# Per-tile reload of the borrowed gate and up weight columns: cast once to an internal DRAM copy, then reloaded from the Activation queue

A Trainium2 kernel in raw Bass, reviewed for correctness before it was run.

## The reference

~~~python
import numpy as np
import jax
import jax.numpy as jnp
def _softmax(x, axis=-1):
    return jax.nn.softmax(x, axis=axis)
def _gelu(x):
    return jax.nn.gelu(x, approximate=True)
def _silu(x):
    return jax.nn.silu(x)
def _sigmoid(x):
    return jax.nn.sigmoid(x)
def _layernorm(x, axis=-1, eps=1e-05):
    m = jnp.mean(x, axis=axis, keepdims=True)
    v = jnp.var(x, axis=axis, keepdims=True)
    return (x - m) / jnp.sqrt(v + eps)
def _scatter_add(tgt, idx, src, axis=0):
    return tgt.at[idx].add(src)
def _segment_sum(src, seg, n):
    return jax.ops.segment_sum(src, seg, n)
kernel_name = 'mk_seq_postln_d1_jaxref_r4_a609ce'
def setup_inputs(seed: int=0):
    np.random.seed(seed)
    _w = jnp.asarray
    def _L0_attn_setup():
        import jax, jax.numpy as jnp
        import numpy as np
        EMB = 512
        HEADS = 16
        HEAD_DIM = EMB // HEADS
        MIN_WINDOW = 64
        MAX_WINDOW = 64
        ROPE_BASE = 10000.0
        def _rotate_half(t):
            x1 = t[..., ::2]
            x2 = t[..., 1::2]
            return jnp.stack((-x2, x1), axis=-1).reshape(t.shape)
        def _rope_tables(seq_len, dtype):
            inv_freq = 1.0 / ROPE_BASE ** (jnp.arange(0, HEAD_DIM, 2, dtype=jnp.float32) / HEAD_DIM)
            pos = jnp.arange(seq_len, dtype=jnp.float32)
            freqs = jnp.outer(pos, inv_freq)
            emb = jnp.concatenate([freqs, freqs], axis=-1)
            return (jnp.cos(emb)[None, None].astype(dtype), jnp.sin(emb)[None, None].astype(dtype))
        def _forward(x, w_qkv, w_out, w_c1, w_c2):
            B, S, _ = x.shape
            scale = HEAD_DIM ** (-0.5)
            qkv = x @ w_qkv.T
            qkv = qkv.reshape(B, S, 3, HEADS, HEAD_DIM).transpose(2, 0, 3, 1, 4)
            q, k, v = (qkv[0], qkv[1], qkv[2])
            cos, sin = _rope_tables(S, x.dtype)
            q = q * cos + _rotate_half(q) * sin
            k = k * cos + _rotate_half(k) * sin
            scores = jnp.einsum('bhqd,bhkd->bhqk', q, k) * scale
            var = jnp.var(x.reshape(B, -1), axis=1, ddof=1)
            var_norm = jax.nn.sigmoid(var * 10.0 - 5.0)
            x_mean = x.mean(axis=1)
            hidden = jax.nn.silu(x_mean @ w_c1.T)
            learned = jax.nn.sigmoid(hidden @ w_c2.T)[:, 0]
            complexity = (var_norm + learned) / 2.0
            window_f = MIN_WINDOW + complexity * (MAX_WINDOW - MIN_WINDOW)
            window = window_f.mean().astype(jnp.int32)
            window = jnp.maximum(jnp.minimum(window, S), MIN_WINDOW)
            pos = jnp.arange(S)
            rel = pos[:, None] - pos[None, :]
            keep = (rel >= 0) & (rel < window)
            scores = jnp.where(keep[None, None], scores, -jnp.inf)
            attn = jax.nn.softmax(scores, axis=-1)
            out = jnp.einsum('bhqk,bhkd->bhqd', attn, v)
            out = out.transpose(0, 2, 1, 3).reshape(B, S, EMB)
            return out @ w_out.T
        key = jax.random.key(seed)
        ks = jax.random.split(key, 5)
        B, S = (2, 512)
        x = jax.random.normal(ks[0], (B, S, EMB), dtype=jnp.float32)
        w_qkv = jax.random.normal(ks[1], (3 * EMB, EMB), dtype=jnp.float32) * EMB ** (-0.5)
        w_out = jax.random.normal(ks[2], (EMB, EMB), dtype=jnp.float32) * EMB ** (-0.5)
        w_c1 = jax.random.normal(ks[3], (EMB // 4, EMB), dtype=jnp.float32) * 0.1 * EMB ** (-0.5)
        w_c2 = jax.random.normal(ks[4], (1, EMB // 4), dtype=jnp.float32) * 0.1 * (EMB // 4) ** (-0.5)
        return {'x': x, 'w_qkv': w_qkv, 'w_out': w_out, 'w_c1': w_c1, 'w_c2': w_c2}
    _L0_attn_in = _L0_attn_setup()
    def _L0_ffn_setup():
        import jax, jax.numpy as jnp
        import numpy as np
        HIDDEN = 512
        INTER = 2048
        B, S = (4, 256)
        def _qmatmul(x, w_int8, scale):
            y = jnp.einsum('bsh,ho->bso', x, w_int8.astype(x.dtype))
            return y * scale
        key = jax.random.key(seed)
        ks = jax.random.split(key, 7)
        x = jax.random.normal(ks[0], (B, S, HIDDEN), dtype=jnp.float32)
        w_gate = jax.random.randint(ks[1], (HIDDEN, INTER), -128, 128, dtype=jnp.int32).astype(jnp.int8)
        w_up = jax.random.randint(ks[2], (HIDDEN, INTER), -128, 128, dtype=jnp.int32).astype(jnp.int8)
        w_down = jax.random.randint(ks[3], (INTER, HIDDEN), -128, 128, dtype=jnp.int32).astype(jnp.int8)
        s_gate = jax.random.uniform(ks[4], (INTER,), dtype=jnp.float32) * 0.02 + 0.001
        s_up = jax.random.uniform(ks[5], (INTER,), dtype=jnp.float32) * 0.02 + 0.001
        s_down = jax.random.uniform(ks[6], (HIDDEN,), dtype=jnp.float32) * 0.02 + 0.001
        return {'x': x, 'w_gate': w_gate, 'w_up': w_up, 'w_down': w_down, 's_gate': s_gate, 's_up': s_up, 's_down': s_down}
    _L0_ffn_in = _L0_ffn_setup()
    _d = {'L0_attn_x': _L0_attn_in['x'], 'L0_attn_w_qkv': _L0_attn_in['w_qkv'], 'L0_attn_w_out': _L0_attn_in['w_out'], 'L0_attn_w_c1': _L0_attn_in['w_c1'], 'L0_attn_w_c2': _L0_attn_in['w_c2'], 'L0_ffn_w_gate': _L0_ffn_in['w_gate'], 'L0_ffn_w_up': _L0_ffn_in['w_up'], 'L0_ffn_w_down': _L0_ffn_in['w_down'], 'L0_ffn_s_gate': _L0_ffn_in['s_gate'], 'L0_ffn_s_up': _L0_ffn_in['s_up'], 'L0_ffn_s_down': _L0_ffn_in['s_down']}
    _x0 = _d['L0_attn_x']
    _d['L0_attn_x'] = jax.random.normal(jax.random.fold_in(jax.random.key(seed), 1), (1, 4096, 512), dtype=_x0.dtype)
    del _x0
    return _d
def reference(L0_attn_x, L0_attn_w_qkv, L0_attn_w_out, L0_attn_w_c1, L0_attn_w_c2, L0_ffn_w_gate, L0_ffn_w_up, L0_ffn_w_down, L0_ffn_s_gate, L0_ffn_s_up, L0_ffn_s_down):
    def _L0_attn_ref(x, w_qkv, w_out, w_c1, w_c2):
        import jax, jax.numpy as jnp
        import numpy as np
        EMB = 512
        HEADS = 16
        HEAD_DIM = EMB // HEADS
        MIN_WINDOW = 64
        MAX_WINDOW = 64
        ROPE_BASE = 10000.0
        def _rotate_half(t):
            x1 = t[..., ::2]
            x2 = t[..., 1::2]
            return jnp.stack((-x2, x1), axis=-1).reshape(t.shape)
        def _rope_tables(seq_len, dtype):
            inv_freq = 1.0 / ROPE_BASE ** (jnp.arange(0, HEAD_DIM, 2, dtype=jnp.float32) / HEAD_DIM)
            pos = jnp.arange(seq_len, dtype=jnp.float32)
            freqs = jnp.outer(pos, inv_freq)
            emb = jnp.concatenate([freqs, freqs], axis=-1)
            return (jnp.cos(emb)[None, None].astype(dtype), jnp.sin(emb)[None, None].astype(dtype))
        def _forward(x, w_qkv, w_out, w_c1, w_c2):
            B, S, _ = x.shape
            scale = HEAD_DIM ** (-0.5)
            qkv = x @ w_qkv.T
            qkv = qkv.reshape(B, S, 3, HEADS, HEAD_DIM).transpose(2, 0, 3, 1, 4)
            q, k, v = (qkv[0], qkv[1], qkv[2])
            cos, sin = _rope_tables(S, x.dtype)
            q = q * cos + _rotate_half(q) * sin
            k = k * cos + _rotate_half(k) * sin
            scores = jnp.einsum('bhqd,bhkd->bhqk', q, k) * scale
            var = jnp.var(x.reshape(B, -1), axis=1, ddof=1)
            var_norm = jax.nn.sigmoid(var * 10.0 - 5.0)
            x_mean = x.mean(axis=1)
            hidden = jax.nn.silu(x_mean @ w_c1.T)
            learned = jax.nn.sigmoid(hidden @ w_c2.T)[:, 0]
            complexity = (var_norm + learned) / 2.0
            window_f = MIN_WINDOW + complexity * (MAX_WINDOW - MIN_WINDOW)
            window = window_f.mean().astype(jnp.int32)
            window = jnp.maximum(jnp.minimum(window, S), MIN_WINDOW)
            pos = jnp.arange(S)
            rel = pos[:, None] - pos[None, :]
            keep = (rel >= 0) & (rel < window)
            scores = jnp.where(keep[None, None], scores, -jnp.inf)
            attn = jax.nn.softmax(scores, axis=-1)
            out = jnp.einsum('bhqk,bhkd->bhqd', attn, v)
            out = out.transpose(0, 2, 1, 3).reshape(B, S, EMB)
            return out @ w_out.T
        return _forward(x, w_qkv, w_out, w_c1, w_c2)
    def _L0_ffn_ref(x, w_gate, w_up, w_down, s_gate, s_up, s_down):
        import jax, jax.numpy as jnp
        import numpy as np
        HIDDEN = 512
        INTER = 2048
        B, S = (4, 256)
        def _qmatmul(x, w_int8, scale):
            y = jnp.einsum('bsh,ho->bso', x, w_int8.astype(x.dtype))
            return y * scale
        gate = jax.nn.silu(_qmatmul(x, w_gate, s_gate))
        up = _qmatmul(x, w_up, s_up)
        fuse = gate * up
        return _qmatmul(fuse, w_down, s_down)
    x = L0_attn_x
    x = _layernorm(x + _L0_attn_ref(x, L0_attn_w_qkv, L0_attn_w_out, L0_attn_w_c1, L0_attn_w_c2), axis=-1)
    x = _layernorm(x + _L0_ffn_ref(x, L0_ffn_w_gate, L0_ffn_w_up, L0_ffn_w_down, L0_ffn_s_gate, L0_ffn_s_up, L0_ffn_s_down), axis=-1)
    return x
_drawn_inputs = setup_inputs
def setup_inputs(seed=0):
    import zlib
    import numpy as np
    out = dict(_drawn_inputs(seed))
    spreads = {}
    factors = {}
    for name, (base, spread) in spreads.items():
        noise = np.random.default_rng([zlib.crc32(name.encode()), seed]).standard_normal(out[name].shape)
        drawn = base * np.exp(spread * noise) if base else spread * noise
        out[name] = jnp.asarray(drawn.astype(out[name].dtype))
    for name, factor in factors.items():
        out[name] = (out[name] * factor).astype(out[name].dtype)
    return out
~~~

## The kernel before

This version passed the check below.

Parts that the change does not touch are left out, as marked.

~~~python
from contextlib import ExitStack
import concourse.bass as bass
from concourse import mybir
F32 = mybir.dt.float32
F16 = mybir.dt.float16
BF16 = mybir.dt.bfloat16
I32 = mybir.dt.int32
ALU = mybir.AluOpType
ACT = mybir.ActivationFunctionType
AX = mybir.AxisListType
P = 128
EMB = 512
HEADS = 16
HEAD_DIM = EMB // HEADS
HALF = HEAD_DIM // 2
WINDOW = 64
REACH = WINDOW + 32
INTER = 2048
EPS = 1e-5
SCALE = float(HEAD_DIM) ** -0.5
KC = EMB // P
TILE = 512
NB = TILE // P
HG = 4
NG = HEADS // HG
STEPS = NB * NG
X1_SCALE = 2.0 ** 10
PROB_BITS = 14
MASKED = -(2.0 ** 120)
EXPONENT_BITS = 0x7F800000
assert STEPS == INTER // P and WINDOW * 2 == P
def done(kind, instruction, steps=1):
    instruction.then_inc(kind[0], steps)
def wait(kind, eng, tile, n):
    sem, per_tile = kind
    value = tile * per_tile + (n + 1)
    if isinstance(value, int) and value <= 0:
        return
    eng.wait_ge(sem, value)
def free_view(ap, dims, offset=0):
    return bass.AP(ap.tensor, ap.offset + offset, [list(ap.ap[0])] + [list(d) for d in dims])
def build(nc, x, xT, w_qkvT, w_outT, w_gate, w_up, w_down, s_gate, s_up, s_down, rope, mask_mid, mask_first, unit,
          out):
    I8 = mybir.dt.int8
    w_gate, w_up, w_down = (w.bitcast(I8) for w in (w_gate, w_up, w_down))
    S = x.shape[0]
    NT = S // TILE
    ctx = ExitStack()
    with ctx:
        def sb(name, shape, dt):
            return ctx.enter_context(nc.sbuf_tensor(name, shape, dt))
        def sem(name):
            return ctx.enter_context(nc.semaphore(name))
        wqkv = sb("wqkv", [P, KC, 3 * EMB], F32)
        w_sums = sb("w_sums", [P, 3, KC // 2, EMB], F32)
        wout = sb("wout", [P, KC, EMB], F32)
        wg = sb("wg", [P, KC, INTER], F16)
        wu = sb("wu", [P, KC, INTER], F16)
        wd = sb("wd", [P, STEPS, EMB], F16)
        mask_tile = sb("mask_tile", [P, P], BF16)
        mask_start = sb("mask_start", [P, P], BF16)
# ... lines 62 to 80 left out
        tables = sb("tables", [P, NB, 4, HALF], F32)
        qkT = sb("qkT", [P, 2 * NB + 1, HEADS, P], F16)
        v_own = sb("v_own", [P, NB, HEADS, 2, HEAD_DIM], F16)
        v_cross = sb("v_cross", [P, NB + 1, HEADS, 2, HEAD_DIM], F16)
        probs = sb("probs", [P, 2, HG, P], F32)
        row_sum = sb("row_sum", [P, 2, HG], F32)
# ... lines 87 to 90 left out
        x1 = sb("x1", [P, NB, EMB], F32)
        x1T = sb("x1T", [P, 2, KC, TILE], F16)
        fuse = sb("fuse", [P, STEPS, 2, TILE], F16)
        ffn_tmp = sb("ffn_tmp", [P, 2, TILE], F32)
        y = sb("y", [P, 2, EMB], F32)
# ... lines 96 to 108 left out
        ROPE_AT, SPLIT_AT = 8, (4, 12)
# ... lines 110 to 116 left out
        def halves(rows):
            return rows.bitcast(F16).rearrange("p (z h c) -> p z h c", z=2, h=HG)
        xT_slots = [halves(xT_sb[:, i, :, :].rearrange("p k t -> p (k t)")) for i in range(NB)]
        y_slots = [halves(y[:, i, :]) for i in range(2)]
        first_split = [wu[:, i // 2, (i % 2) * 2 * HG * P:(i % 2 + 1) * 2 * HG * P]
                       .rearrange("p (z h c) -> p z h c", z=2, h=HG) for i in range(2 * KC)]
        FIRST_SPLIT = len(first_split)
        wd_slots = [halves(wd[:, 2 * i:2 * i + 2, :].rearrange("p s n -> p (s n)").bitcast(F32)) for i in range(NB)]
        wg_slots = [wg[:, i, 0:2 * HG * P].rearrange("p (z h c) -> p z h c", z=2, h=HG) for i in range(KC)]
        first_probsT = wg_slots + wd_slots
        FIRST_TURNED = len(first_probsT)
        next_xT = fuse32[:, 0:KC * TILE]
        rope_other = [fuse32[:, i * EMB:(i + 1) * EMB] for i in range(4)]
        wd32 = wd[:, :, :].rearrange("p s n -> p (s n)").bitcast(F32)
        first_rope_other = [wd32[:, (NB + i) * EMB:(NB + i + 1) * EMB] for i in range(4)]
        bank = [ctx.enter_context(nc.psum_tensor(f"bank{i}", [P, 512], F32)) for i in range(8)]
        bank32 = [b[:, :] for b in bank]
        S_BANKS, O_BANK = (4, 6, 5), 7
        FIRST_S_BANKS = (4, 1, 0)
        V_BANKS = (0, 1, 2, 3)
        QK_BANKS = ((0, 1), (2, 3), (4, 7), (6, 5))
        FIRST_QK_BANKS = ((2, 3), (0, 1), (5, 6), (2, 3))
        FIRST_V_BANKS = (7, 1, 0, 3)
        FIRST_PROJ_BANKS = (2, 4, 6, 5)
        DOWN_BANKS = (5, 7)
        FIRST_PARTS = (2, 2, 1, 1)
        LAST_HALVES = (slice(0, 3 * EMB // 4), slice(3 * EMB // 4, EMB))
        STORED_HALVES = (slice(0, EMB // 2), slice(EMB // 2, EMB))
        LAST_BANKS = (6, 7)
        def ev(name, per_tile):
            return sem(name), per_tile
        v_done = ev("v_done", NB)
        qk_done = ev("qk_done", NB)
        first_product = ev("first_product", 2)
        second_product = ev("second_product", 2)
        fifth_product = ev("fifth_product", 2)
        sixth_product = ev("sixth_product", 2)
        seventh_product = ev("seventh_product", 2)
        scores_done = ev("scores_done", STEPS)
        pv_done = ev("pv_done", STEPS)
        gate_done = ev("gate_done", STEPS)
        up_done = ev("up_done", STEPS)
        down_done = ev("down_done", NB)
        last_half_done = sem("last_half_done")
        last_half_read = sem("last_half_read")
        last_y_ready = sem("last_y_ready")
        last_y_moved = sem("last_y_moved")
        proj_done = ev("proj_done", NB)
        v_high = ev("v_high", NB)
        qk_high = ev("qk_high", 4 * NB)
        fuse_high = ev("fuse_high", STEPS)
        exp_done = ev("exp_done", STEPS)
        probs_high = ev("probs_high", STEPS)
        tanh_done = ev("tanh_done", STEPS)
        x1_high = ev("x1_high", NB)
        first_kept = ev("first_kept", 2)
        pair_summed = ev("pair_summed", 14)
        x_summed = ev("x_summed", 8)
        o_product = ev("o_product", 12)
        o_first_kept = ev("o_first_kept", 2)
        o_summed = ev("o_summed", 16)
        front_o_added = ev("front_o_added", 4)
        back_o_added = ev("back_o_added", 4)
        out_weights_added = ev("out_weights_added", 4)
        columns_in = ev("columns_in", 32)
        w_summed = sem("w_summed")
        k_carried = ev("k_carried", 1)
        tables_scaled = ev("tables_scaled", 1)
        rope_read = ev("rope_read", NB)
        rope_done = ev("rope_done", NB)
        qk_low = ev("qk_low", NB)
        first_qk_low = sem("first_qk_low")
        max_done = ev("max_done", STEPS)
        bias_done = ev("bias_done", STEPS)
        gated = ev("gated", STEPS)
        fused = ev("fused", STEPS)
        fuse_low = ev("fuse_low", STEPS)
        sum_inverted = ev("sum_inverted", STEPS)
        probs_ready = ev("probs_ready", STEPS)
        probs_low = ev("probs_low", STEPS)
        v_low = ev("v_low", NB)
        o_kept = ev("o_kept", STEPS // 2)
        down_read = ev("down_read", NB)
        ln2_chain = ev("ln2_chain", 4 * NB)
        y_ready = ev("y_ready", NB)
        proj_read = ev("proj_read", NB)
        ln1_chain = ev("ln1_chain", 3 * NB)
        x1_ready = ev("x1_ready", NB)
# ... lines 205 to 218 left out
        xT_in = [ev(f"xT_in{j}", 16) for j in range(NB)]
        passed = sem("passed")
        tables_in = sem("tables_in")
        rows_in = sem("rows_in")
# ... lines 223 to 232 left out
        SETUP_MAXIMA = 2 * KC + NB + 2
# ... lines 234 to 236 left out
        V_SETUP_STEPS = 9
# ... lines 238 to 276 left out
        def x_quarters(i):
            low, high = slice(0, KC // 2), slice(KC // 2, KC)
            front, back = xT_sb[:, 2 * i, :, :], xT_sb[:, 2 * i + 1, :, :]
            return front[:, low, :], front[:, high, :], back[:, low, :], back[:, high, :]
        def w_quarters():
            low, high = slice(0, KC // 2), slice(KC // 2, KC)
            even, odd = slice(0, EMB), slice(EMB, 2 * EMB)
            return wqkv[:, low, even], wqkv[:, low, odd], wqkv[:, high, even], wqkv[:, high, odd]
        HALF_EMB = EMB // 2
        SWAPPED = 4 * P
        def o_quarters(i):
            front, back = (o_rows[:, 2 * i + b, :].rearrange("p (k t) -> p k t", k=KC) for b in range(2))
            low, high = slice(0, KC // 2), slice(KC // 2, KC)
            return front[:, low, :], front[:, high, :], back[:, low, :], back[:, high, :]
        def added_o(i, s):
            if i == 0:
                return wg[:, s, SWAPPED:2 * SWAPPED].bitcast(F32).rearrange("p (k t) -> p k t", k=KC // 2)
            return x1T[:, 0, :, :].rearrange("p k t -> p (k t)").bitcast(F32)\
                .rearrange("p (s k t) -> p s k t", s=4, k=KC // 2)[:, s, :, :]
        def out_quarters():
            low, high = slice(0, KC // 2), slice(KC // 2, KC)
            left, right = slice(0, HALF_EMB), slice(HALF_EMB, EMB)
            return wout[:, low, left], wout[:, low, right], wout[:, high, left], wout[:, high, right]
        def added_out(n):
            home = (wg, wu)[n // 2]
            return home[:, n % 2 * (KC // 2):(n % 2 + 1) * (KC // 2), 0:SWAPPED].bitcast(F32)
        def o_places(i):
            return tuple(bank32[b][:, 0:HALF_EMB] for b in ((0, 1, 4, 6), (2, 3, 4, 6))[i])
# ... lines 305 to 312 left out
        SUM_BACK_RIGHT = (0, 0)
        SUM_FRONT_LEFT = (1, 4)
        SUM_SECOND = (2, 1)
        SUM_THIRD = (3, 3)
        SUM_FOURTH = (4, 2)
        SUM_BACK = (5, 5)
        SUM_BACK_LEFT = (6, 6)
        SUM_FRONT = (7, 7)
        def wait_o_sum(eng, a, i, place):
            wait(o_summed, eng, a - 1, 8 * i + place[i])
        O_FIRST, O_SEVENTH, O_SECOND, O_SIXTH, O_FIFTH, O_FOURTH = range(6)
# ... lines 324 to 346 left out
        def low_operands(j, i, ffn):
            z, odd = i // 2, i % 2
            part = slice(odd * HALF, (odd + 1) * HALF)
            twice = slice(2, 4) if z == 0 else slice(1, 4, 2)
            exact = free_view(rope_place(j, ffn)[2 * odd], [[HALF, HEADS], [0, 2], [1, HALF]], z * EMB // 2)
            high = free_view(qk_split[j % 2][:, z, 0, 0, part], [[P, HEADS], [0, 2], [1, HALF]])
# ... lines 353 to 375 left out
        def _(sp):
            def load_xT(a, j, ffn=True):
                wait(*((pv_done, sp, a - 1, STEPS - 1) if ffn else (v_done, sp, a - 1, j)))
                src = xT.rearrange("(k p) s -> p k s", p=P)[:, :, bass.ds(a * TILE + j * P, P)]
                sp.dma_start(xT_sb[:, j, :, :], src).then_inc(xT_in[j][0], 16)
            def load_tables(a):
                wait(rope_read, sp, a - 1, NB - 1)
                src = rope[bass.ds(a * TILE, TILE), :].rearrange("(b p) c -> p b c", p=P)
                sp.dma_start(tables[:, :, :, :].rearrange("p b c i -> p b (c i)"), src).then_inc(tables_in, 16)
            def turn_qk(a, j, sides=range(2)):
                if j == 2 and not (isinstance(a, int) and a == 0):
# ... lines 387 to 397 left out
            def first_turn_qk(j):
                wait_qk_low(sp, 0, j)
                sp.sem_inc(passed, 1)
                heads = HEADS // FIRST_PARTS[j]
                for part in range(FIRST_PARTS[j]):
# ... lines 403 to 406 left out
            def first_turn_one(j, z):
                if z == 0:
                    sp.wait_ge(first_q_low, j - 1)
                else:
                    wait_qk_low(sp, 0, j)
                sp.sem_inc(passed, 1)
                sp.dma_start_transpose(turned_block(z, j), split_flat[j % 2][:, z * HEADS * P:(z + 1) * HEADS * P])\
                    .then_inc(first_qkT_in[j][0], 16)
            def cross_v(a, j):
                wait(v_low, sp, a, j)
                for src, dst, b in ((slice(0, WINDOW), slice(WINDOW, P), j), (slice(WINDOW, P), slice(0, WINDOW), j + 1)):
                    sp.dma_start(v_cross[dst, b, :, :, :].rearrange("p h z d -> p (h z d)"),
                                 v_own[src, j, :, :, :].rearrange("p h z d -> p (h z d)")).then_inc(v_cross_in[j][0], 16)
            def load_rows(a, j):
                if j == 0:
                    wait(scores_done, sp, a, 2 * NG - 1)
                sp.dma_start(x_rows[:, j, :], x[bass.ds(a * TILE + j * P, P), :]).then_inc(rows_in, 16)
            def turn_probs(a, s, ffn):
                wait(pv_done, sp, a, s - (4 if ffn else FIRST_TURNED))
                sp.sem_inc(passed, 1)
                if ffn and s in (2, 3):
                    wait(ln2_chain, sp, a - 2, 4 * s)
                    sp.sem_inc(passed, 1)
                wait(probs_low, sp, a, s)
                sp.sem_inc(passed, 1)
                sp.dma_start_transpose(probsT_place(s, ffn).rearrange("p z h c -> p (z h) c"),
                                       split_place(s, ffn).rearrange("p z h c -> p (z h c)"))\
                    .then_inc(probsT_in[s % 4][0] if ffn else first_probsT_in[s % FIRST_TURNED], 16)
            def turn_x1(f, j):
                wait(x1_low, sp, f, j)
                sp.sem_inc(passed, 1)
                sp.dma_start_transpose(x1T[:, :, :, j * P:(j + 1) * P].rearrange("p z k t -> p (z k) t"),
                                       x1_split[:, j, :, :].rearrange("p z n -> p (z n)")).then_inc(x1T_in[j // 2][0], 16)
# ... lines 440 to 475 left out
            def body(t, attn, ffn, more, first_x1=False):
                a, f = t, t - 1
                if attn:
# ... lines 479 to 494 left out
                    if more:
                        for j in range(NB):
                            load_xT(a + 1, j)
                        load_tables(a + 1)
                    wait(proj_done, sp, a, NB - 1)
                    sp.sem_inc(passed, 1)
                    for j in range(NB):
                        turn_x1(a, j)
# ... lines 503 to 515 left out
        def _(pool):
# ... lines 517 to 532 left out
            def keep_x1(a, j, ffn):
                wait(x1_ready, pool, a, j)
                if not ffn:
                    pool.sem_inc(x1_moved[0], 1)
                    return
                pool.sem_inc(passed, 1)
                pool.wait_ge(y_moved[j], a * 16)
                pool.sem_inc(passed, 1)
                done(x1_moved, pool.tensor_copy(x1[:, j, :], rows_place(ffn)[:, j, :]))
            def sum_second_x():
# ... lines 543 to 575 left out
                elif n == 2:
                    wait(out_weights_added, pool, a - 1, 1)
                    last = pool.tensor_tensor(added_out(3), high_left, added_out(1), ALU.subtract)
                else:
                    last = pool.tensor_tensor(added_out(0), low_right, low_left, ALU.subtract)
                done(out_weights_added, last)
            def add_front_o(a, f, n):
                front_low, front_high, back_low, back_high = o_quarters(0)
                if n == 0:
                    wait(up_done, pool, f, 7)
                    wait(o_kept, pool, a, 3)
                    last = pool.tensor_tensor(added_o(0, 0), back_low, back_high, ALU.add)
                elif n == 1:
                    last = pool.tensor_tensor(added_o(0, 2), front_low, back_low, ALU.subtract)
                elif n == 2:
                    wait(front_o_added, pool, a - 1, 0)
                    last = pool.tensor_tensor(added_o(0, 1), added_o(0, 0), front_low, ALU.subtract)
                else:
                    wait(front_o_added, pool, a - 1, 2)
                    last = pool.tensor_tensor(added_o(0, 3), front_high, added_o(0, 1), ALU.subtract)
                done(front_o_added, last)
            def reload_columns(a):
                wait(proj_done, pool, a, NB - 1)
                pool.sem_inc(passed, 1)
                for src, dst, columns in ((w_gate, wg, slice(0, 2 * SWAPPED)), (w_up, wu, slice(0, SWAPPED))):
                    done(columns_in, pool.dma_start(dst[:, :, columns],
                                                    src.rearrange("(k p) n -> p k n", p=P)[:, :, columns]), 16)
            def split_low(a, j, ffn, parts=range(4)):
                for i in parts:
                    wait(qk_high, pool, a, 4 * j + i)
                    last = pool.tensor_tensor(*low_operands(j, i, ffn), ALU.subtract)
                    if i == 1 and not ffn:
                        last.then_inc(first_q_low, 1)
                if parts[-1] == 3:
                    done(qk_low, last, 1 if ffn or j > 2 else 3)
            def rope_sums(a, j, ffn):
                place = rope_place(j, ffn)
                wait(rope_read, pool, a, j)
                pool.tensor_tensor(place[0], place[0], place[1], ALU.subtract)
                done(rope_done, pool.tensor_tensor(place[2], place[2], place[3], ALU.add))
            def invert_deviation1(a, j):
                i = j % 2
                wait(ln1_chain, pool, a, 3 * j + 2)
                done(rstd1, pool.tensor_tensor(rstd[:, i:i + 1], mean_var[:, i, 1:2], half_power[:, :], ALU.pow))
            def first():
                a, ffn = 0, False
                rope_sums(a, 2, ffn)
                for s in range(STEPS):
                    split_probs(a, s, ffn)
                    if s == 0:
                        split_low(a, 2, ffn)
                    if s == 2:
                        rope_sums(a, 3, ffn)
                    if s in (3, 4):
                        split_low(a, 3, ffn, range(2 * (s - 3), 2 * (s - 2)))
                    if s in (9, 10, 12):
                        sum_w({9: 0, 10: 1, 12: 2}[s])
                invert_deviation1(a, 0)
                sum_second_x()
                invert_deviation1(a, 1)
                for i in range(FIRST_TURNED):
                    pool.wait_ge(first_probsT_in[i], 16 * STEPS // FIRST_TURNED)
                wait(pv_done, pool, a, STEPS - 5)
                for src, dst in ((w_gate, wg), (w_up, wu)):
                    pool.dma_start(dst[:, :, :], src.rearrange("(k p) n -> p k n", p=P)).then_inc(wffn_in, 16)
                sum_w(3)
                split_low(a + 1, 0, True, range(2))
                invert_deviation1(a, 2)
                split_low(a + 1, 0, True, range(2, 4))
                for j in range(2):
                    keep_x1(a, j, ffn)
                invert_deviation1(a, 3)
                for j in range(2, NB):
                    keep_x1(a, j, ffn)
            def body(t, attn, ffn, more, loads=False):
                a, f = t, t - 1
                if attn:
                    for j in range(1, NB):
                        split_low(a, j, ffn)
                for s in range(STEPS):
                    if attn and s:
                        split_probs(a, s - 1, ffn)
                    if s:
                        split_fuse(f, s - 1)
                    if attn and 5 <= s < 9:
                        add_out_weights(a, f, s - 5)
                    if attn and 11 <= s < 15:
                        add_front_o(a, f, s - 11)
                    if loads and s in (6, 8, 10, 12):
                        if s == 6:
                            wait(qk_low, pool, 0, NB - 1)
                            pool.sem_inc(passed, 1)
                            wait(pv_done, pool, 0, STEPS - 1)
                        part = slice((s // 2 - 3) * STEPS // 4, (s // 2 - 2) * STEPS // 4)
                        pool.dma_start(wd[:, part, :], w_down.rearrange("(s p) n -> p s n", p=P)[:, part, :])\
                            .then_inc(wd_in, 16)
                if attn:
                    split_probs(a, STEPS - 1, ffn)
                split_fuse(f, STEPS - 1)
                if attn:
                    for j in range(NB):
                        invert_deviation1(a, j)
                        if j == 1:
                            reload_columns(a)
                for j in range(NB):
                    i = 2 + j % 2
                    wait(ln2_chain, pool, f, 4 * j + 3)
                    done(rstd2, pool.tensor_tensor(rstd[:, i:i + 1], mean_var[:, i, 1:2], half_power[:, :], ALU.pow))
                    if attn and j >= 2:
                        for kept in range(2 * j - 4, 2 * j - 2):
                            keep_x1(a, kept, ffn)
                if more:
                    split_low(a + 1, 0, ffn)
            first()
            body(1, True, True, True, True)
            with pool.Fori(2, NT - 1) as t:
                body(t, True, True, True)
            body(NT - 1, True, True, False)
            body(NT, False, True, False)
        @block.tensor
        def _(pe):
            def product(dst, pairs):
                for i, (lhsT, rhs) in enumerate(pairs):
                    last = pe.matmul(dst, lhsT, rhs, start=(i == 0), stop=(i == len(pairs) - 1))
                return last
            def qkv(j, part, dst, parts=range(KC)):
                cols = slice(part * EMB, (part + 1) * EMB)
                for k in parts:
                    last = pe.matmul(dst, xT_sb[:, j, k, :], wqkv[:, k, cols], start=(k == 0), stop=(k == KC - 1))
# ... lines 705 to 777 left out
            def scores(a, s, ffn):
                b, g = s // NG, s % NG
                dst = s_bank(s, ffn)
                if not ffn:
# ... lines 782 to 790 left out
                    for quarter in range(4):
                        rows = slice(quarter * P // 4, (quarter + 1) * P // 4)
                        pe.matmul(dst[rows, :].rearrange("p (h c) -> p h c", h=HG), unit_rows[:, rows],
                                  free_view(mask[:, :], [[0, HG], [1, P]]), start=True, stop=False)
# ... lines 795 to 803 left out
                for h in range(HG):
                    head = HG * g + h
                    for quarter in range(4):
                        rows = slice(quarter * P // 4, (quarter + 1) * P // 4)
                        at, to = (b + 1) * P + rows.start - WINDOW, h * P + rows.start % WINDOW
                        last = pe.matmul(dst[rows, to:to + REACH], qkT[:, b, head, rows], keys_in_row[:, head, at:at + REACH],
                                         start=ffn, stop=ffn or h == HG - 1)
                done(scores_done, last)
            def weigh_v(a, s, ffn):
# ... lines 813 to 829 left out
                done(pv_done, last)
            def inner(w, s, dst, rows=slice(0, TILE)):
                cols = slice(s * P, (s + 1) * P)
                return product(dst[:, rows], [(w[:, k, cols], x1T[:, z, k, rows]) for k in range(KC) for z in range(2)])
            def project_o(a, j, ffn):
# ... lines 835 to 837 left out
                wait(*((rope_read, pe, a, NB - 1), (probs_ready, pe, a, STEPS - 1), (probs_ready, pe, a, STEPS - 3),
                       (probs_ready, pe, a, STEPS - 2))[j])
                done(proj_done, product(proj_bank(j), [(o_rows[:, j, k * P:(k + 1) * P], wout[:, k, :]) for k in range(KC)]))
            def project_o_pair(a, i):
                front_left, front_right, back_left, back_right = o_places(i)
# ... lines 843 to 867 left out
                wait_o_sum(pe, a, i, SUM_FOURTH)
                done(proj_done, quarter(front_right, added_o(i, 3), high_right), 2)
            def spread_maximum(a):
                wait(xmax_found, pe, a - 1, 0)
# ... lines 872 to 874 left out
            def down(f, j, attn):
# ... lines 876 to 881 left out
                if j == 0:
                    pe.wait_ge(wd_in, 4 * 16)
                rows = slice(j * P, (j + 1) * P)
                ending = not attn and j == NB - 1
                for cols in LAST_HALVES if ending else (slice(0, EMB),):
                    dst = bank32[LAST_BANKS[LAST_HALVES.index(cols)] if ending else DOWN_BANKS[j % 2]]
                    for s in range(STEPS):
# ... lines 889 to 949 left out
            def body(t, attn, ffn, more):
# ... lines 951 to 957 left out
                for s in range(STEPS):
                    gate_bank, up_bank = bank32[2 * (s % 2)], bank32[2 * (s % 2) + 1]
                    rows = slice(0, TILE)
                    if s == 0 and not attn:
                        wait(columns_in, pe, f - 1, 31)
                        wait(proj_read, pe, f, 1)
                        wait_x1T(pe, f, 0)
                        rows = slice(TILE // 2, TILE)
                        inner(wg, s, gate_bank, slice(0, TILE // 2))
                    if s == 0:
                        pe.wait_ge(wffn_in, 2 * 16)
                        for half in range(2):
                            wait_x1T(pe, f, half)
                    if s == 0:
                        wait(columns_in, pe, f - 1, 31)
                    if s >= 2:
                        wait(gated, pe, f, s - 2)
                    elif attn:
                        wait(v_low, pe, a, 2 * s + 1)
                    elif s == 1:
                        wait(proj_read, pe, f, 3)
                    done(gate_done, inner(wg, s, gate_bank, rows))
                    if s >= 2:
                        wait(fused, pe, f, s - 2)
                    done(up_done, inner(wu, s, up_bank))
                    if attn:
                        if s == 0:
# ... lines 985 to 1007 left out
        def _(act):
            def copy(dst, src, scale=1.0):
                return act.activation(dst, src, ACT.Copy, scale=scale)
            def keep_fuse_high(f, s):
                wait(fused, act, f, s)
# ... lines 1013 to 1019 left out
            def split_high(a, j, ffn, parts=range(4)):
# ... lines 1021 to 1023 left out
                for i in parts:
                    z, odd = i // 2, i % 2
                    src = free_view(rope_place(j, ffn)[2 * odd], [[HALF, HEADS], [0, 2], [1, HALF]], z * EMB // 2)
                    twice = slice(0, 2) if z == 0 else slice(0, 4, 2)
                    done(qk_high, copy(qk_split[j % 2][:, z, :, twice, odd * HALF:(odd + 1) * HALF], src))
            def keep_v(a, j, ffn):
                if ffn:
                    wait(proj_done, act, a - 1, j)
                if j == 0 and not ffn:
                    act.wait_ge(v_setup, V_SETUP_STEPS)
                wait(v_done, act, a, j)
                done(v_high, copy(v_own[:, j, :, 0, :], v_bank(j, ffn).rearrange("p (h d) -> p h d", h=HEADS),
                                  v_scale[:, 1:2]))
            def carry_v(a):
                wait(scale_chain, act, a - 1, 7)
                wait_v_cross(act, a - 1, NB - 1)
                copy(v_cross[0:WINDOW, 0, :, :, :].rearrange("p h z d -> p (h z d)"),
                     v_cross[0:WINDOW, NB, :, :, :].rearrange("p h z d -> p (h z d)"), carry_scale[0:WINDOW, :])
            def keep_first(a, i):
                wait(first_product, act, a - 1, turn_of(i))
                if i:
                    wait(ln2_chain, act, a - 2, 4 * 2)
                done(first_kept, copy(kept_products(i)[0], pair_banks(i)[0]))
            def keep_o_first(a, i):
                wait(o_product, act, a - 1, 6 * i + O_FIRST)
                wait(*((probs_low, act, a, STEPS - 2) if i else (fuse_low, act, a - 1, STEPS - 2)))
                done(o_first_kept, copy(o_kept_products(i)[0], o_places(i)[0]))
            def squares(dst, src, unused):
                act.activation(unused, src, ACT.Square, accum_out=dst).then_inc(v_setup, 1)
            def exponentials(a, s, ffn):
                wait(bias_done, act, a, s)
                wait(sum_inverted, act, a, s - 2)
                for h in range(HG):
                    unit = s_bank(s, ffn)[:, h * P:(h + 1) * P]
                    last = act.activation(unit, unit, ACT.Exp,
                                          bias=neg_max[:, s % 2, h // 3, h % 3:h % 3 + 1], scale=qk_scale[:, 2:3],
                                          accum_out=row_sum[:, s % 2, h:h + 1])
                done(exp_done, last)
            def keep_probs_high(a, s, ffn):
                if s == 0 and ffn:
                    wait(v_done, act, a, NB - 1)
                buffers = 2 if ffn else FIRST_SPLIT
                if s >= buffers:
                    wait_probsT(act, a, s - buffers, ffn)
                wait(probs_ready, act, a, s)
                done(probs_high, copy(split_place(s, ffn)[:, 0, :, :], probs_place(s, ffn)))
            def split_x1_high(a, j, ffn):
                wait(x1_ready, act, a, j)
                done(x1_high, copy(x1_split[:, j, 0, :], rows_place(ffn)[:, j, :], X1_SCALE))
            def first():
# ... lines 1074 to 1077 left out
                act.wait_ge(next_xT_in, 16)
                squares(largest[:, 4:5], next_xT, wg[:, 0:2, :].rearrange("p k n -> p (k n)").bitcast(F32))
                split_high(a, 1, ffn)
                exponentials(a, 0, ffn)
# ... lines 1082 to 1102 left out
            def body(t, attn, ffn, more):
# ... lines 1104 to 1116 left out
                    if attn and s >= 2:
                        exponentials(a, s, ffn)
                    if attn and s >= 2 and s % 2:
                        keep_probs_high(a, s - 1, ffn)
                    gate_tanh(f, s)
                    if attn and s - 1 in SPLIT_AT:
                        wait_qkT(act, a, 2 + SPLIT_AT.index(s - 1))
                    if attn and s == 0:
                        keep_probs_high(a, s, ffn)
                    if attn and s == 1:
                        wait(qk_low, act, a, NB - 1)
                    if s:
                        keep_fuse_high(f, s - 1)
                if attn:
                    keep_probs_high(a, STEPS - 1, ffn)
                keep_fuse_high(f, STEPS - 1)
                if attn:
                    for i in range(2):
                        keep_o_first(a, i)
                    for j in range(NB):
                        split_x1_high(a, j, ffn)
                for j in range(NB):
                    if more and j == 2:
                        keep_first(a + 1, 0)
                    wait(y_ready, act, f, j)
                    cols = STORED_HALVES[1] if not attn and j == NB - 1 else slice(0, EMB)
                    dst = out[bass.ds(f * TILE + j * P, P), cols]
                    act.dma_start(dst, x1[:, j, cols]).then_inc(y_moved[j], 16)
                if more:
                    keep_first(a + 1, 1)
                    split_high(a + 1, 0, ffn)
                    carry_v(a + 1)
                    split_high(a + 1, 1, ffn)
            for k in range(KC):
                act.dma_start(xT_sb[:, 0:2, k, :], xT[k * P:(k + 1) * P, 0:2 * P].rearrange("p (b t) -> p b t", b=2))\
                    .then_inc(first_xT_in[k], 16)
            act.dma_start(raw_const[:, 0:P], mask_first).then_inc(const_in, 16)
            act.dma_start(raw_const[:, P:2 * P], mask_mid).then_inc(const_in, 16)
            act.dma_start(raw_const[:, 2 * P:3 * P], unit).then_inc(const_in, 16)
            for src, dst in ((s_gate, s_raw[:, 0:STEPS]), (s_up, s_raw[:, STEPS:2 * STEPS])):
                act.dma_start(dst, src).then_inc(const_in, 16)
            act.wait_ge(consts_ready, 1)
            copy(warm[:, :], tanh_scale[:, 0:1])
            bodies(act, first, body)
        @block.vector
        def _(dve):
            def rope_products(a, j, ffn, parts=range(4), paired=False):
# ... lines 1164 to 1173 left out
                for part in parts:
                    i = (0, 3, 1, 2)[part]
                    src = (even, odd, odd, even)[i]
                    last = dve.tensor_tensor(free_view(place[i], heads), free_view(src, heads), table(i), ALU.mult)
                if parts[-1] == 3:
                    done(rope_read, last)
# ... lines 1180 to 1292 left out
            def add_front_right(a, i):
                wait(proj_done, dve, a, 2 * i + 1)
                wait_o_sum(dve, a, i, SUM_FRONT)
                done(proj_read, add_to_rows(x_rows[:, 2 * i, HALF_EMB:], o_places(i)[1]), 2)
# ... lines 1297 to 1344 left out
            def add_x(a, j, ffn):
                wait(proj_done, dve, a, j)
                rows = rows_place(ffn)[:, j, :]
                done(proj_read, dve.scalar_tensor_tensor(out=rows, in0=proj_bank(j), scalar=first_unscale[:, :], in1=rows,
# ... lines 1349 to 1722 left out
_OUT = (1, 4096, 512)
def kernel(L0_attn_x, L0_attn_w_qkv, L0_attn_w_out, L0_attn_w_c1, L0_attn_w_c2, L0_ffn_w_gate, L0_ffn_w_up,
# ... lines 1725 to 1762 left out
    args = [nc.dram_tensor(n, a.shape, mybir.dt.from_np(a.dtype), kind="ExternalInput").ap()
            for n, a in arrays.items()]
    out = nc.dram_tensor("out", (n_rows, EMB), F32, kind="ExternalOutput").ap()
# ... lines 1766 to 1769 left out
~~~

## The change

Each attention tile after the first borrows the first columns of `wg` and `wu` as scratch for operand sums of the output projection and then restores them. Until now Pool restored them with a casting DMA from the int8 weights in every such tile. This version casts those columns once, during the first tile, into the fp16 DRAM tensors `kept_gate` and `kept_up`. The Activation engine then restores them with plain copies, which takes the descriptor work off Pool in the steady loop.

~~~diff
--- before.py
+++ after.py
@@ -142,8 +142,10 @@
         FIRST_PARTS = (2, 2, 1, 1)
         LAST_HALVES = (slice(0, 3 * EMB // 4), slice(3 * EMB // 4, EMB))
         STORED_HALVES = (slice(0, EMB // 2), slice(EMB // 2, EMB))
         LAST_BANKS = (6, 7)
+        kept_gate = nc.dram_tensor("kept_gate", (P, KC, 2 * 4 * P), F16, kind="Internal").ap()
+        kept_up = nc.dram_tensor("kept_up", (P, KC, 4 * P), F16, kind="Internal").ap()
         def ev(name, per_tile):
             return sem(name), per_tile
         v_done = ev("v_done", NB)
         qk_done = ev("qk_done", NB)
@@ -179,8 +181,9 @@
         back_o_added = ev("back_o_added", 4)
         out_weights_added = ev("out_weights_added", 4)
         columns_in = ev("columns_in", 32)
         w_summed = sem("w_summed")
+        columns_kept = sem("columns_kept")
         k_carried = ev("k_carried", 1)
         tables_scaled = ev("tables_scaled", 1)
         rope_read = ev("rope_read", NB)
         rope_done = ev("rope_done", NB)
@@ -593,14 +596,11 @@
                 else:
                     wait(front_o_added, pool, a - 1, 2)
                     last = pool.tensor_tensor(added_o(0, 3), front_high, added_o(0, 1), ALU.subtract)
                 done(front_o_added, last)
-            def reload_columns(a):
-                wait(proj_done, pool, a, NB - 1)
-                pool.sem_inc(passed, 1)
-                for src, dst, columns in ((w_gate, wg, slice(0, 2 * SWAPPED)), (w_up, wu, slice(0, SWAPPED))):
-                    done(columns_in, pool.dma_start(dst[:, :, columns],
-                                                    src.rearrange("(k p) n -> p k n", p=P)[:, :, columns]), 16)
+            def keep_columns():
+                for src, kept, columns in ((w_gate, kept_gate, slice(0, 2 * SWAPPED)), (w_up, kept_up, slice(0, SWAPPED))):
+                    pool.dma_start(kept, src.rearrange("(k p) n -> p k n", p=P)[:, :, columns]).then_inc(columns_kept, 16)
             def split_low(a, j, ffn, parts=range(4)):
                 for i in parts:
                     wait(qk_high, pool, a, 4 * j + i)
                     last = pool.tensor_tensor(*low_operands(j, i, ffn), ALU.subtract)
@@ -637,8 +637,9 @@
                     pool.wait_ge(first_probsT_in[i], 16 * STEPS // FIRST_TURNED)
                 wait(pv_done, pool, a, STEPS - 5)
                 for src, dst in ((w_gate, wg), (w_up, wu)):
                     pool.dma_start(dst[:, :, :], src.rearrange("(k p) n -> p k n", p=P)).then_inc(wffn_in, 16)
+                keep_columns()
                 sum_w(3)
                 split_low(a + 1, 0, True, range(2))
                 invert_deviation1(a, 2)
                 split_low(a + 1, 0, True, range(2, 4))
@@ -674,10 +675,8 @@
                 split_fuse(f, STEPS - 1)
                 if attn:
                     for j in range(NB):
                         invert_deviation1(a, j)
-                        if j == 1:
-                            reload_columns(a)
                 for j in range(NB):
                     i = 2 + j % 2
                     wait(ln2_chain, pool, f, 4 * j + 3)
                     done(rstd2, pool.tensor_tensor(rstd[:, i:i + 1], mean_var[:, i, 1:2], half_power[:, :], ALU.pow))
@@ -1047,8 +1046,14 @@
             def keep_o_first(a, i):
                 wait(o_product, act, a - 1, 6 * i + O_FIRST)
                 wait(*((probs_low, act, a, STEPS - 2) if i else (fuse_low, act, a - 1, STEPS - 2)))
                 done(o_first_kept, copy(o_kept_products(i)[0], o_places(i)[0]))
+            def reload_columns(a):
+                wait(proj_done, act, a, NB - 1)
+                act.sem_inc(passed, 1)
+                act.wait_ge(columns_kept, 2 * 16)
+                for kept, dst in ((kept_gate, wg[:, :, 0:2 * SWAPPED]), (kept_up, wu[:, :, 0:SWAPPED])):
+                    done(columns_in, act.dma_start(dst, kept), 16)
             def squares(dst, src, unused):
                 act.activation(unused, src, ACT.Square, accum_out=dst).then_inc(v_setup, 1)
             def exponentials(a, s, ffn):
                 wait(bias_done, act, a, s)
@@ -1134,8 +1139,10 @@
                     for i in range(2):
                         keep_o_first(a, i)
                     for j in range(NB):
                         split_x1_high(a, j, ffn)
+                        if j == 1:
+                            reload_columns(a)
                 for j in range(NB):
                     if more and j == 2:
                         keep_first(a + 1, 0)
                     wait(y_ready, act, f, j)
~~~

## The check

The check is the build for the chip, then a run in the instruction-level simulator with its race detector on. The run must end, and the outputs must be finite and agree with the reference within bounds. The ways it can end:

A. it passes
B. a data race: two accesses to the same memory (SBUF, PSUM or DRAM) that nothing orders, a PSUM bank conflict among them
C. a semaphore race: a wait that different increments can meet, or an increment or clear that is not ordered with a wait and can change what the wait sees
D. deadlock or hang: instructions wait on each other for ever, whether the build finds the cycle, the simulator stops, or the run times out
E. NaN or inf turns up in an output or on the way
F. wrong values: finite, but they differ from the reference by more than the check allows
G. a read of memory that was never written or still holds another tile's data, or an access out of bounds
H. the build refuses the kernel: no space, an operand or instruction that the hardware rules do not allow, or a check of the builder such as low-precision accumulation
I. the chip stops the program with an error

## The review, before the run

**Scratch columns of `wg` and `wu` (highest risk).** Pool writes them through `added_out` (columns 0:512 of `wg` and `wu`) and `added_o(0, s)` (`wg` columns 512:1024). PE reads them in `project_o_pair`. The reload covers exactly `wg[:, :, 0:2 * SWAPPED]` and `wu[:, :, 0:SWAPPED]`, with `SWAPPED` = 512.

- The reload still follows `wait(proj_done, act, a, NB - 1)`, value 4a+4, which is PE's last quarter product of the tile. PE consumes all four `added_out` and all four `added_o(0, s)` blocks. Pool's writes, and Pool's own reads of `added_out(1)` and `added_o(0, 1)`, are therefore ordered before the reload through PE, with no need for Pool's program order.
- PE's gate and up reads of these columns belong to steps 0 to 7, earlier in PE's own order.

**Reload to next use.** `columns_in` gets 2×16 per tile for a = 1..7. PE waits `wait(columns_in, pe, f - 1, 31)`, which is 32f.

- At t=1 the value is 0 and the wait is skipped. At t=2 it is 32, and at t=8 it is 224 = 7×32.
- The reload of tile a+1 is behind `proj_done` of that tile. PE signals that only after it has passed the wait for 32a, so later increments cannot meet an earlier wait.
- Pool's next scratch writes sit behind `up_done`, after PE's `columns_in` wait (shown for `add_front_o`).

**DRAM copies.** Pool writes both once in `first()`, 16 increments each on `columns_kept`. The reader waits for `2 * 16`, the full total, so neither copy can still be in flight. Later tiles only read them.

**Deadlock on Activation.** The new wait sits between `split_x1_high(a, 1)` and `split_x1_high(a, 2)`.

- Row 2 is a front row. `add_front_right` waits `proj_done` at 2i+1 = 3 for i=1, so `x1_ready(a, 2)` already implied `proj_done(a, 3)`. Activation would have blocked there anyway, and no new cycle arises.
- Both `keep_o_first` calls, which PE needs, come earlier.
- Pool issued the `columns_kept` DMAs during tile 0, and they depend on nothing later.
- The y stores, and Pool's `keep_x1` wait on `y_moved`, stay behind events that still occur.

**Ordering lost on Pool.** Pool no longer waits for `proj_done`. Its next operation, `invert_deviation1(a, 2)`, waits on `ln1_chain` for row 2, which the Vector engine produces after its own wait for `proj_done(a, 3)`. The reuse of `rstd[:, i]` was never ordered by the removed wait, and `first()` runs the same sequence without one.

**DMA legality.** The cast int8 to fp16 stays on Pool; the Trainium skill's page "DMA: Bandwidth & Descriptors" ties casting DMAs to the GpSimd queue. The Activation DMAs are fp16 to fp16. Shapes agree: (128, 4, 1024) and (128, 4, 512) on both sides. Gate has 512 row runs, far below the descriptor limits. No transpose stream is added.

**Wait placement.** The wait on `proj_done` is followed by `act.sem_inc(passed, 1)`. The `columns_kept` wait stands directly before a DMA, as `wait(y_ready, act, f, j)` already does. No wait on `passed` appears in the shown code.

**Numerics and initialisation.** Int8 values are exact in fp16, so the restored bytes equal the original load. Nothing unwritten is read.

**Resources.** There is one more semaphore and two small DRAM tensors; SBUF and PSUM are unchanged.

**Least trust.** The DRAM-to-DRAM casting copy in `keep_columns`, together with `kind="Internal"`, is the only kind of operation with no counterpart in the shown code. A builder restriction there is the main remaining doubt. The elided PE waits in `project_o_pair` are second, but the version before relied on them too.

Chances: A 82, B 5, C 2, D 3, E 1, F 1, G 1, H 4, I 1.

Forecast: A.

## The result

The version passed the check. It also gave the right result on a Trainium2 chip.

## Which parts matter

Each of these was run through the same check:

- the change without its part at lines 1051 to 1138 (from `def squares(dst, src, unused):`) of the kernel before: deadlocked ("DeadlockException: Deadlock detected! / simulate(): machine quiescent with 8 timeline(s) still parked — deadlock: /   core 0 I-1095: parked on SemWait { wait: SyncWait { sync_type: semaphore, id: 121, ant_name: Some("probs_high"), wait_mode: sem_ge_reg, wait_value: None, wait_reg: Some("Pool_tmp_1092") }, receive_overhead_ns: 35 }")

## Why

**The event still has a producer for every wait.** `reload_columns(a)` runs once per tile for a = 1 to 7: in the `Fori(1, NT - 1)` trips 1 to 6, and in `body(NT - 1, ...)`, with NT = 4096 / 512 = 8. Each call adds 2×16 through `done(columns_in, act.dma_start(dst, kept), 16)`, 224 in all. PE's `wait(columns_in, pe, f - 1, 31)` asks for 32f. That is 0 and skipped at t = 1, 32 at t = 2, and 224 at t = 8.

The run without the Activation part decides this point. The diff had already removed Pool's reload, so with neither version nothing raises `columns_in`. PE's first non-zero wait, at t = 2, stands in code order before `done(gate_done, inner(wg, s, gate_bank, rows))`. Activation's body has `gate_tanh(f, s)` before its s = 0 call of `keep_probs_high(a, s, ffn)`. Pool's `split_probs(a, s - 1, ffn)` follows at its s = 1.

So Pool waits for Activation, Activation for PE, and PE for a reload nobody issues. The reported Pool wait on `probs_high` with a register value fits. The waits inside `gate_tanh` and `split_probs` are left out, so those two links are inferred.

**The scratch is not overwritten early.** `wait(proj_done, act, a, NB - 1)` is the same condition Pool used. It asks for 4a + 4, which PE reaches with the last `done(proj_done, ..., 2)` of `project_o_pair`. The gate and up steps that use these columns (0 to 7 for `wg`, 0 to 3 for `wu`) come before that on PE. The shown increment is 2 per pair, so index 2 (4a + 3) would be met by the same last increment. Index 0 or 1 would be met after the first pair; not run.

**The saved copy is complete before use.** The two casting copies each raise `columns_kept` by 16, once, and every reload waits `act.wait_ge(columns_kept, 2 * 16)`. Nothing clears it, so the constant serves all seven calls. Waiting for 16 could pass on a mixture of the two copies' increments; not run.

**Two reloads never mix on one semaphore.** The reload for tile a + 1 needs that tile's `proj_done`, which PE reaches only after its wait for 32a. Later increments therefore cannot satisfy an earlier wait.

**The new blocking wait on Activation closes no cycle.** It follows both `keep_o_first` calls and `split_x1_high(a, 1, ffn)`. The next step needs `x1_ready` of row 2, whose right half is added by `add_front_right(a, 1)` behind `wait(proj_done, dve, a, 2 * i + 1)`, index 3. Activation would wait for the same event one line later. Placed before `keep_o_first`, the wait could hold up a copy the projection needs; not run, and the consumers of `o_first_kept` are left out.

**Casting stays where it is allowed.** The int8 to fp16 conversion is still issued from Pool. The Activation copies are fp16 to fp16 with equal shapes. Int8 values are exact in fp16, so the restored columns equal the first load.

**Not settled.** No run drops the `columns_kept` wait or moves the call. Whether Pool's former `proj_done` wait also protected `rstd` is answered only by the clean pass. No timing is shown.

## On a chip

The simulator pass alone leaves open whether copies landing in real order respect the waits. The Trainium skill's page "DMA: Bandwidth & Descriptors" says only the full increment means the data has landed, and the waits on `columns_kept` (new) and `columns_in` (unchanged) both ask for full totals. This version also gave the right result on a chip, which shows correctness there but no timing.

## The review in hindsight

The forecast was right. The step that decided it was the count "At t=1 the value is 0 and the wait is skipped. At t=2 it is 32, and at t=8 it is 224 = 7×32", together with the check that Activation would have blocked on row 2 anyway. The run without the reload confirms that PE depends on those increments.

One flaw: "PE consumes all four `added_out` and all four `added_o(0, s)` blocks" was stated as fact, though most of `project_o_pair` is left out. It should have been marked as inferred from the earlier passing version, which issued its reload under the same `proj_done` wait.

The main doubt, a DRAM-to-DRAM casting copy into a `kind="Internal"` tensor, was a fair one that the printed code could not close; the build accepted it.

## What to carry to other kernels

When a DMA moves to another engine's queue, recount its completion event against every wait: a consumer left without a producer can surface as a deadlock reported on a different engine and semaphore. Compare the new engine's blocking wait with what its next instruction already requires; if that implies the same event, that wait closes no cycle of its own, but any other wait moved with the DMA, and any ordering the old engine loses, must still be checked. When data is staged through DRAM, make the reader wait for the full total of all the writes. Keep a casting DMA on the GpSimd queue, and move only the plain copy to a hardware queue.
